# A change to a kernel

A Trainium2 kernel in Tile for eight cores. Each change is traced through the code before it is run; then its result is given, and at the end why.

## The inputs

From the reference program:

~~~python
kernel_name = 'mk_sandwich_d1_jaxref_r8_d1d55c'
~~~

The reference program's inputs, by name, type and shape, before any split over the cores:

~~~text
L0_attn_x: bfloat16 [4, 1024, 128]
L0_attn_W_dq: bfloat16 [128, 32]
L0_attn_W_uq: bfloat16 [32, 128]
L0_attn_W_dkv: bfloat16 [128, 32]
L0_attn_W_uk: bfloat16 [32, 128]
L0_attn_W_uv: bfloat16 [32, 128]
L0_attn_W_o: bfloat16 [128, 128]
L0_ffn_wqkv: bfloat16 [2, 128, 1536]
L0_ffn_q_scale: bfloat16 [2, 64]
L0_ffn_k_scale: bfloat16 [2, 64]
L0_ffn_wo: bfloat16 [2, 512, 128]
L0_ffn_ln_g: bfloat16 [2, 128]
L0_ffn_ln_b: bfloat16 [2, 128]
L0_ffn_w1: bfloat16 [2, 128, 682]
L0_ffn_b1: bfloat16 [2, 682]
L0_ffn_w2: bfloat16 [2, 341, 128]
L0_ffn_b2: bfloat16 [2, 128]
~~~

## The kernel

This version passes the check below.

~~~python
import ml_dtypes
import numpy as np
import concourse.bass as bass
from concourse import mybir
BF = mybir.dt.bfloat16
F32 = mybir.dt.float32
ACT = mybir.ActivationFunctionType
ALU = mybir.AluOpType
S = 1024
T = 580
BASE1 = 448
NEG = -1e30
CHUNKS = [(0, 256), (256, 324)]
def input_shard_spec():
    return {
        "L0_attn_x": (("core_a", "core_b"), None, None),
        "L0_attn_W_uq": (None, "hbm"),
        "L0_attn_W_uk": (None, "hbm"),
        "L0_attn_W_uv": (None, "hbm"),
    }
def _tables():
    D = 64
    half_idx = np.arange(0, D, 2, dtype=np.float64)
    inv = 1.0 / 10000.0 ** (half_idx / D)
    base = (half_idx + 0.4 * D) / (1.4 * D)
    out = np.zeros((2, 4, 128, T), np.float64)
    for h in range(2):
        t = np.arange(T) + h * BASE1
        f = inv[:, None] * t[None, :]
        power = (t - 512) / 32.0
        sc = base[:, None] ** power[None, :]
        c, s = np.cos(f), np.sin(f)
        cq = np.concatenate([c * sc, c * sc], 0)
        sq = np.concatenate([-s * sc, s * sc], 0)
        ck = np.concatenate([c / sc, c / sc], 0)
        sk = np.concatenate([-s / sc, s / sc], 0)
        for i, a in enumerate((cq, sq, ck, sk)):
            out[h, i] = np.concatenate([a, a], 0)
    return out.astype(ml_dtypes.bfloat16)
def _consts():
    ident = np.eye(128)
    r = np.arange(64)[:, None]
    q = np.arange(64)[None, :]
    cur = np.where(q >= r, 0.0, NEG)
    prev = np.where(r >= q, 0.0, NEG)
    none = np.full((64, 64), NEG)
    ev, od, ev0 = np.concatenate([cur, prev]), np.concatenate([prev, cur]), np.concatenate([cur, none])
    rep = lambda m: np.tile(m[:, None, :], (1, 4, 1)).reshape(128, 256)
    mask = np.concatenate([rep(ev), rep(od)], 1)
    mask0 = np.concatenate([rep(ev0), rep(od)], 1)
    k = np.arange(128)[:, None]
    tri = np.where(k <= np.arange(128)[None, :], 0.0, NEG)
    sel16 = np.zeros((128, 8, 16))
    for t in range(8):
        sel16[:64, t, 2 * t] = 1
        sel16[64:, t, 2 * t + 1] = 1
    etop = np.zeros((128, 128))
    etop[:64, :64] = np.eye(64)
    ebot = ident - etop
    onesp = np.zeros((128, 4, 32))
    for a in range(4):
        onesp[:, a, 8 * a:8 * a + 8] = 1
    c = np.concatenate([ident, tri, onesp.reshape(128, 128), np.zeros((128, 128)), etop, ebot, np.ones((128, 128)), sel16.reshape(128, 128), mask, mask0], 1)
    selb = np.zeros((16, 8, 128))
    for t in range(8):
        selb[2 * t, t, :64] = 1
        selb[2 * t + 1, t, 64:] = 1
    return c.astype(ml_dtypes.bfloat16), selb.reshape(16, 1024).astype(ml_dtypes.bfloat16)
def kernel(tc, ins, outs):
    nc = tc.nc
    out = outs[0]
    g = {k.replace("L0_attn_", "a_").replace("L0_ffn_", "f_"): v for k, v in ins.items()}
    PE, DVE, AC, PL, SP = nc.tensor, nc.vector, nc.scalar, nc.gpsimd, nc.sync
    mm = PE.matmul
    pid = nc.partition_id()
    half = pid % 2
    tab_np = _tables()
    cst_np, selb_np = _consts()
    tab_d = nc.inline_tensor(tab_np, name="ropetab")
    cst_d = nc.inline_tensor(cst_np, name="cst")
    selb_d = nc.inline_tensor(selb_np, name="selbt")
    x = g["a_x"]
    BLK = [(b * 128, min(128, T - b * 128)) for b in range(5)]
    import contextlib
    st = contextlib.ExitStack()
    with st:
        cp = st.enter_context(tc.sbuf_pool(name="const", bufs=1))
        wk = st.enter_context(tc.sbuf_pool(name="work", bufs=3))
        sm = st.enter_context(tc.sbuf_pool(name="small", bufs=4))
        def ct(shape, name, dt=BF):
            return cp.tile(shape, dt, name=name)
        xall = ct([128, 8, 128], "xall")
        SP.dma_start(out=xall[:, 0:4, :], in_=x[0, 0:512, :].rearrange("(b p) c -> p b c", p=128))
        wd = ct([128, 64], "wd")
        AC.dma_start(out=wd[:, 0:32], in_=g["a_W_dq"][:, :])
        AC.dma_start(out=wd[:, 32:64], in_=g["a_W_dkv"][:, :])
        cst = ct([128, cst_np.shape[1]], "cst")
        SP.dma_start(out=cst[:, 0:512], in_=cst_d[:, 0:512])
        wu = ct([64, 64], "wu")
        AC.dma_start(out=wu[0:32, :], in_=g["a_W_uq"][:, :])
        AC.dma_start(out=wu[32:64, :], in_=g["a_W_uk"][:, :])
        wuv = ct([64, 64], "wuv")
        AC.dma_start(out=wuv[32:64, :], in_=g["a_W_uv"][:, :])
        SP.dma_start(out=xall[:, 4:8, :], in_=x[0, 512:1024, :].rearrange("(b p) c -> p b c", p=128))
        cs_ = lambda i: cst[:, 128 * i:128 * i + 128]
        ident, tri, zer, etop, ebot, ones = cs_(0), cs_(1), cs_(3), cs_(4), cs_(5), cs_(6)
        onesp = cs_(2).rearrange("p (t c) -> p t c", c=32)
        sel16 = cs_(7).rearrange("p (t c) -> p t c", c=16)
        maskA, mask0 = cst[:, 1024:1536], cst[:, 1536:2048]
        eps = ct([128, 1], "eps", F32)
        DVE.memset(eps[:], 1e-5)
        wup = ct([64, 2, 128], "wup")
        DVE.memset(wup[:], 0)
        VP = ct([128, 8, 8, 32], "VP")
        PL.memset(VP[:, 0:4], 0)
        PL.memset(VP[:, 4:8], 0)
        for p0 in (0, 32):
            w_ = wu[p0:p0 + 32, :].rearrange("p (a j d) -> p a j d", a=2, d=8)
            A_ = wup[p0:p0 + 32, 0, :].rearrange("p (j s) -> p j s", s=32)
            B_ = wup[p0:p0 + 32, 1, :].rearrange("p (j s) -> p j s", s=32)
            DVE.tensor_copy(out=A_[:, :, 0:8], in_=w_[:, 0, :, :])
            DVE.tensor_copy(out=B_[:, 2:4, 0:8], in_=w_[:, 1, 0:2, :])
            DVE.tensor_copy(out=B_[:, 0:2, 0:8], in_=w_[:, 1, 2:4, :])
        def rstd_of(mv, n, m=128):
            r = sm.tile([128, 8], F32, name="rstd")
            AC.activation(out=r[0:m, 0:n], in_=mv[0:m, 0:n, 1], func=ACT.Ln, bias=eps[0:m, :])
            AC.activation(out=r[0:m, 0:n], in_=r[0:m, 0:n], func=ACT.Exp, scale=-0.5)
            return r
        def stats(src, mv, i, m):
            bs = sm.tile([128, 6], F32, name="bnst")
            DVE.bn_stats(out=bs[0:m, :], in_=src)
            DVE.bn_aggr(out=mv[0:m, i, :], in_=bs[0:m, :])
        def lnorm_block(src, m, dst, mv, r, i):
            DVE.tensor_scalar(out=dst, in0=src, scalar1=mv[0:m, i, 0:1], scalar2=r[0:m, i:i + 1], op0=ALU.subtract, op1=ALU.mult)
        AC.preload_act_table_set("natural_log_exp_and_others")
        SL = 1028
        QT = ct([128, 2, S], "QT")
        KT = ct([128, 2, S], "KT")
        every = ct([64, 8, SL], "every")
        OT = ct([64, SL], "OT")
        xnT = ct([128, S], "xnT")
        cT = ct([64, S], "cT")
        DVE.memset(OT[:, S:SL], 0)
        def load_rest():
            L = {}
            L["xown"] = xown = ct([128, 5, 128], "xown")
            SP.dma_start(out=xown[:, 0:4, :], in_=x[0, bass.ds(half * BASE1, 512), :].rearrange("(b p) c -> p b c", p=128))
            SP.dma_start(out=xown[0:64, 4, :], in_=x[0, bass.ds(half * BASE1 + 512, 64), :])
            SP.dma_start(out=xown[64:68, 4, :], in_=x[0, 576:580, :])
            L["woa"] = woa = ct([64, 2, 128], "woa")
            SP.dma_start(out=woa[:], in_=g["a_W_o"][:, :].rearrange("(r p) c -> p r c", p=64))
            SP.dma_start(out=cst[:, 512:2048], in_=cst_d[:, 512:2048])
            L["selb"] = ct([16, 1024], "selb")
            SP.dma_start(out=L["selb"][:], in_=selb_d[:, :])
            qk4 = ct([4, 64], "qk4")
            SP.dma_start(out=qk4[0:2, :], in_=g["f_q_scale"][:, :])
            SP.dma_start(out=qk4[2:4, :], in_=g["f_k_scale"][:, :])
            vec6 = ct([6, 128], "vec6")
            SP.dma_start(out=vec6[0:2, :], in_=g["f_ln_g"][:, :])
            SP.dma_start(out=vec6[2:4, :], in_=g["f_ln_b"][:, :])
            SP.dma_start(out=vec6[4:6, :], in_=g["f_b2"][:, :])
            b1r = ct([2, 682], "b1r")
            SP.dma_start(out=b1r[:], in_=g["f_b1"][:, :])
            L["b2r"] = ct([1, 128], "b2r")
            SP.dma_start(out=L["b2r"][:], in_=g["f_b2"][1:2, :])
            tabs = ct([128, 4, T], "tabs")
            SP.dma_start(out=tabs[:], in_=tab_d[bass.ds(half, 1), :, :, :].rearrange("o k p t -> p (o k) t"))
            for nm, shp in (("wq", [128, 1536]), ("wsw", [128, 16, 2, 32]), ("wo", [128, 4, 128]), ("w1", [128, 682]), ("w2", [114, 3, 128])):
                L[nm] = [ct(shp, f"{nm}{l}") for l in range(2)]
            for l in range(2):
                SP.dma_start(out=L["wq"][l][:], in_=g["f_wqkv"][l, :, :])
                wv_ = L["wq"][l][:, 0:1024].rearrange("p (h two d) -> p h two d", two=2, d=32)
                PL.tensor_copy(out=L["wsw"][l][:, :, 0, :], in_=wv_[:, :, 1, :])
                PL.tensor_copy(out=L["wsw"][l][:, :, 1, :], in_=wv_[:, :, 0, :])
                SP.dma_start(out=L["wo"][l][:], in_=g["f_wo"][l, :, :].rearrange("(c p) n -> p c n", p=128))
                SP.dma_start(out=L["w1"][l][:], in_=g["f_w1"][l, :, :])
                SP.dma_start(out=L["w2"][l][0:114, 0:2, :], in_=g["f_w2"][l, 0:228, :].rearrange("(c p) n -> p c n", p=114))
                SP.dma_start(out=L["w2"][l][0:113, 2, :], in_=g["f_w2"][l, 228:341, :])
            svd = ct([4, 2, 2, 64], "svd")
            for r in range(2):
                DVE.tensor_copy(out=svd[:, 0, r, :], in_=qk4[:])
                DVE.tensor_copy(out=svd[:, 1, r, 0:32], in_=qk4[:, 32:64])
                DVE.tensor_copy(out=svd[:, 1, r, 32:64], in_=qk4[:, 0:32])
            vp = ps1.tile([128, 64], F32, name="od", bufs=2)
            mm(vp[:, 0:4], lhsT=svd[:, 0, :, :].rearrange("p r d -> p (r d)"), rhs=ident[0:4, 0:4], start=True, stop=True)
            mm(vp[:, 4:8], lhsT=svd[:, 1, :, :].rearrange("p r d -> p (r d)"), rhs=ident[0:4, 0:4], start=True, stop=True)
            mm(vp[:, 8:14], lhsT=vec6[:], rhs=ident[0:6, 0:6], start=True, stop=True)
            i = 14
            for h2 in range(2):
                for (o_, n_) in HC:
                    mm(vp[0:n_, i:i + 2], lhsT=b1r[:, 341 * h2 + o_:341 * h2 + o_ + n_], rhs=ident[0:2, 0:2], start=True, stop=True)
                    i += 2
            vt_ = ct([128, 32], "vecT", F32)
            DVE.tensor_copy(out=vt_[:, 0:14], in_=vp[:, 0:14])
            DVE.tensor_copy(out=vt_[0:113, 14:26], in_=vp[0:113, 14:26])
            DVE.tensor_copy(out=vt_[96:114, 14:18], in_=vp[96:114, 14:18])
            DVE.tensor_copy(out=vt_[96:114, 20:24], in_=vp[96:114, 20:24])
            L["col"] = lambda i: vt_[:, i:i + 1]
            L["tabl"] = [ct([128, 4, T], "tabl0"), tabs]
            for l in range(2):
                for i, c_ in enumerate((l, 4 + l, 2 + l, 6 + l)):
                    DVE.tensor_scalar(out=L["tabl"][l][:, i, :], in0=tabs[:, i, :], scalar1=vt_[:, c_:c_ + 1], scalar2=None, op0=ALU.mult)
            return L
        HC = [(0, 114), (114, 114), (228, 113)]
        cc_ctx = []
        with tc.psum_pool(name="ps1", bufs=1) as ps1:
            for hb in range(2):
                mv = sm.tile([128, 4, 2], F32, name="mv1")
                for b in range(4):
                    stats(xall[:, 4 * hb + b, :], mv, b, 128)
                r = rstd_of(mv, 4)
                tp = ps1.tile([128, 512], BF, name="od", bufs=2)
                for b in range(4):
                    xn = wk.tile([128, 128], BF, name="xn")
                    lnorm_block(xall[:, 4 * hb + b, :], 128, xn[:], mv, r, b)
                    PE.transpose(tp[:, 128 * b:128 * b + 128], xn[:], ident)
                cs = slice(512 * hb, 512 * hb + 512)
                DVE.tensor_copy(out=xnT[:, cs], in_=tp[:])
                cps = ps1.tile([64, 512], F32, name="od", bufs=2)
                mm(cps[:], lhsT=wd[:], rhs=xnT[:, cs], start=True, stop=True)
                DVE.tensor_copy(out=cT[:, cs], in_=cps[:])
                for ab in range(2):
                    for p0, dst in ((0, QT), (32, KT)):
                        pp = ps1.tile([128, 512], F32, name="od", bufs=2)
                        mm(pp[:], lhsT=wup[p0:p0 + 32, ab, :], rhs=cT[p0:p0 + 32, cs], start=True, stop=True)
                        if p0 == 0 or hb == 1:
                            DVE.tensor_copy(out=dst[:, ab, cs], in_=pp[:])
                        else:
                            AC.copy(out=dst[:, ab, cs], in_=pp[:])
                vp_ = ps1.tile([128, 4, 64], F32, name="od", bufs=2)
                for b in range(4):
                    mm(vp_[:, b, :], lhsT=cT[32:64, 512 * hb + 128 * b:512 * hb + 128 * b + 128], rhs=wuv[32:64, :], start=True, stop=True)
                for a in range(2):
                    for j in range(4):
                        DVE.tensor_copy(out=VP[:, 4 * hb:4 * hb + 4, 4 * a + j, 8 * j:8 * j + 8], in_=vp_[:, :, 32 * a + 8 * j:32 * a + 8 * j + 8])
            def attn1(qc):
                od = ps1.tile([128, 512], F32, name="od", bufs=2)
                nkb = 4 * (qc + 1)
                for kb in range(nkb):
                    q0 = max(0, 128 * kb - 512 * qc)
                    n = 512 - q0
                    diag = kb >= 4 * qc
                    for j in range(4):
                        sp = ps1.tile([128, 2, 512], F32, name="sp", bufs=3)
                        for ab, rt in ((0, j), (1, (j + 2) % 4)):
                            rr = slice(32 * rt, 32 * rt + 32)
                            mm(sp[:, ab, 0:n], lhsT=KT[rr, ab, 128 * kb:128 * kb + 128], rhs=QT[rr, ab, 512 * qc + q0:512 * qc + 512], start=True, stop=not diag, tile_position=(32 * rt, 0))
                        if diag:
                            for ab in range(2):
                                mm(sp[:, ab, 0:128], lhsT=ident, rhs=tri, start=False, stop=True)
                        pt = wk.tile([128, 2, 512], BF, name="pt", bufs=4)
                        AC.activation(out=pt[:, :, 0:n], in_=sp[:, :, 0:n], func=ACT.Exp, scale=float(1.0 / np.sqrt(8.0)))
                        fl = dict(start=(kb == 0 and j == 0), stop=(kb == nkb - 1 and j == 3))
                        mm(od[0:32, q0:512], lhsT=VP[:, kb, j, :], rhs=pt[:, 0, 0:n], tile_position=(0, 0), **fl)
                        mm(od[32:64, q0:512], lhsT=VP[:, kb, 4 + j, :], rhs=pt[:, 1, 0:n], tile_position=(0, 32), **fl)
                        mm(od[64:96, q0:512], lhsT=onesp[:, j, :], rhs=pt[:, 0, 0:n], tile_position=(0, 64), **fl)
                        mm(od[96:128, q0:512], lhsT=onesp[:, j, :], rhs=pt[:, 1, 0:n], tile_position=(0, 96), **fl)
                ld = wk.tile([64, 512], F32, name="ld", bufs=2)
                AC.activation(out=ld[:], in_=od[64:128, :], func=ACT.Ln)
                AC.activation(out=ld[:], in_=ld[:], func=ACT.Exp, scale=-1.0)
                DVE.tensor_tensor(out=OT[:, 512 * qc:512 * qc + 512], in0=od[0:64, :], in1=ld[:], op=ALU.mult)
            attn1(0)
            L = load_rest()
            attn1(1)
        with tc.collective(replica_groups=[list(range(8))], shared_outs=[every[:]], sems=2) as cc:
            i0 = cc.remote_dma_broadcast_einops(every[:, :, 0:512], OT[:, 0:512], remote_sem=cc.sems[0], repeat="R p f -> S p R f")
            i1 = cc.remote_dma_broadcast_einops(every[:, :, 512:SL], OT[:, 512:SL], remote_sem=cc.sems[1], repeat="R p f -> S p R f")
            cc.wait_inc(cc.sems[0], i0, acquire=[every[:, :, 0:512]])
            cc.wait_inc(cc.sems[1], i1, acquire=[every[:, :, 512:SL]])
        xown, woa, selb, b2r, col = L["xown"], L["woa"], L["selb"], L["b2r"], L["col"]
        wq, wsw, wo, w1, w2, tabl = (L[k] for k in ("wq", "wsw", "wo", "w1", "w2", "tabl"))
        lng = lambda l: col(8 + l)
        lnb = lambda l: col(10 + l)
        b2c = lambda l: col(12 + l)
        b1 = lambda l, i, n: col(14 + 2 * i + l)[0:n, :]
        ps = st.enter_context(tc.psum_pool(name="ps2", bufs=1))
        def pst(shape, dt=F32, name="mm", bufs=5):
            return ps.tile(shape, dt, name=name, bufs=bufs)
        XS = [ct([128, 64 + T + 2], f"XS{l}") for l in range(2)]
        kT = [ct([128, 4, 64 + T], f"kT{l}") for l in range(2)]
        qT = [ct([128, 4, T], f"qT{l}") for l in range(2)]
        VO = [ct([128, 5, 512], f"VO{l}") for l in range(2)]
        VE = [ct([128, 6, 512], f"VE{l}") for l in range(2)]
        OTn = [ct([128, 4, 1 + T], f"OTn{l}") for l in range(2)]
        hT2 = [ct([128, T], f"hT2{l}") for l in range(2)]
        uT = [ct([114, 3, T], f"uT{l}") for l in range(2)]
        z1 = ct([128, 5, 128], "z1", F32)
        for l in range(2):
            PL.memset(XS[l][:, 0:65], 0)
            PL.memset(XS[l][:, 64 + T:66 + T], 0)
            PL.memset(kT[l][:, :, 0:64], 0)
            PL.memset(OTn[l][:, :, 0:1], 0)
            PL.memset(VE[l][64:128, 0, :], 0)
        pp_ = PE.partition_id()
        ebase = (pp_ // 2) * (2 * SL) + (pp_ % 2) * BASE1
        evf = every[:].rearrange("p r f -> p (r f)")
        yA = pst([128, 4, 128])
        yB = pst([128, 128])
        ysl = lambda b: yA[:, b, :] if b < 4 else yB[:]
        mv2 = sm.tile([128, 5, 2], F32, name="mv2", bufs=2)
        DVE.memset(mv2[:], 1.0)
        mv3 = sm.tile([128, 5, 2], F32, name="mv2", bufs=2)
        DVE.memset(mv3[:], 1.0)
        for b, (ub, m) in enumerate(BLK):
            for r in range(2):
                mm(ysl(b)[0:m, :], lhsT=evf[:, bass.ds(ebase + r * SL + ub, m)], rhs=woa[:, r, :], start=(r == 0), stop=(r == 1))
            stats(ysl(b)[0:m, :], mv2, b, m)
        r2 = rstd_of(mv2, 5)
        for b, (ub, m) in enumerate(BLK):
            DVE.scalar_tensor_tensor(out=z1[0:m, b, :], in0=ysl(b)[0:m, :], scalar=r2[0:m, b:b + 1], in1=xown[0:m, b, :], op0=ALU.mult, op1=ALU.add)
            stats(z1[0:m, b, :], mv3, b, m)
        r3 = rstd_of(mv3, 5)
        mr = sm.tile([128, 5], F32, name="mr", bufs=1)
        DVE.tensor_tensor(out=mr[:], in0=mv2[:, :, 0], in1=r2[:, 0:5], op=ALU.mult)
        tpA = pst([128, 512], BF)
        tpB = pst([128, 128], BF)
        for b, (ub, m) in enumerate(BLK):
            hn = wk.tile([128, 128], BF, name="hn")
            lnorm_block(z1[0:m, b, :], m, hn[0:m, :], mv3, r3, b)
            PE.transpose(tpA[:, ub:ub + m] if b < 4 else tpB[:, 0:m], hn[0:m, :], ident[0:m, 0:m])
        for tp_, u0, n in ((tpA, 0, 256), (tpA, 256, 256), (tpB, 512, 68)):
            c0 = u0 % 512
            DVE.tensor_copy(out=XS[0][0:64, 64 + u0:64 + u0 + n], in_=tp_[0:64, c0:c0 + n])
            AC.copy(out=XS[0][64:128, 65 + u0:65 + u0 + n], in_=tp_[64:128, c0:c0 + n])
        x1 = ct([128, 5, 128], "x1", F32)
        for b, (ub, m) in enumerate(BLK):
            PL.tensor_scalar(out=x1[0:m, b, :], in0=z1[0:m, b, :], scalar1=mr[0:m, b:b + 1], scalar2=None, op0=ALU.subtract)
        res = ct([128, 5, 128], "res")
        PL.memset(res[:, 4, :], 0)
        def cblks(c):
            u0, n = CHUNKS[c]
            return [(b, ub, m) for b, (ub, m) in enumerate(BLK) if u0 <= ub < u0 + n]
        def stage_a(l, c):
            u0, n = CHUNKS[c]
            X = XS[l]
            hx = X[:, 64 + u0:64 + u0 + n]
            ss = pst([16, 512], name="ss", bufs=1)
            sums = []
            for t in range(8):
                A = pst([128, 512])
                mm(A[:, 0:n], lhsT=wq[l][:, 128 * t:128 * t + 128], rhs=hx, start=True, stop=True)
                B = pst([128, 512])
                mm(B[:, 0:n], lhsT=wsw[l][:, 2 * t:2 * t + 2, :, :].rearrange("p a b c -> p (a b c)"), rhs=hx, start=True, stop=True)
                sq = wk.tile([128, 324], BF, name="sq")
                AC.activation(out=sq[:, 0:n], in_=A[:, 0:n], func=ACT.Square)
                mm(ss[:, 0:n], lhsT=sel16[:, t, :], rhs=sq[:, 0:n], start=(t == 0), stop=(t == 7))
                i = 0 if t < 4 else 2
                a_ = wk.tile([128, 324], BF, name="ra")
                b_ = wk.tile([128, 324], BF, name="rb")
                DVE.tensor_tensor(out=a_[:, 0:n], in0=A[:, 0:n], in1=tabl[l][:, i, u0:u0 + n], op=ALU.mult)
                DVE.tensor_tensor(out=b_[:, 0:n], in0=B[:, 0:n], in1=tabl[l][:, i + 1, u0:u0 + n], op=ALU.mult)
                s_ = wk.tile([128, 324], BF, name="rs", bufs=12)
                PL.tensor_tensor(out=s_[:, 0:n], in0=a_[:, 0:n], in1=b_[:, 0:n], op=ALU.add)
                sums.append(s_)
            rc = wk.tile([16, 324], F32, name="rc")
            DVE.tensor_scalar_max(rc[:, 0:n], ss[:, 0:n], 1e-24)
            rl = wk.tile([16, 324], F32, name="rl")
            AC.activation(out=rl[:, 0:n], in_=rc[:, 0:n], func=ACT.Ln)
            rn = wk.tile([16, 324], BF, name="rn")
            AC.activation(out=rn[:, 0:n], in_=rl[:, 0:n], func=ACT.Exp, scale=-0.5)
            for t in (4, 0, 5, 1, 6, 2, 7, 3):
                R = pst([128, 512])
                mm(R[:, 0:n], lhsT=selb[:, 128 * t:128 * t + 128], rhs=rn[:, 0:n], start=True, stop=True)
                dst = qT[l][:, t, u0:u0 + n] if t < 4 else kT[l][:, t - 4, 64 + u0:64 + u0 + n]
                DVE.tensor_tensor(out=dst, in0=R[:, 0:n], in1=sums[t][:, 0:n], op=ALU.mult)
        def stage_v(l, c):
            X = XS[l]
            for b, ub, m in cblks(c):
                vps = pst([128, 512])
                mm(vps[0:m, :], lhsT=X[:, 64 + ub:64 + ub + m], rhs=wq[l][:, 1024:1536], start=True, stop=True)
                AC.copy(out=VO[l][0:m, b, :], in_=vps[0:m, :])
                PL.tensor_copy(out=VE[l][0:64, b, :], in_=VO[l][0:64, b, :])
                if m == 128:
                    PL.tensor_copy(out=VE[l][64:128, b + 1, :], in_=VO[l][64:128, b, :])
        def stage_b(l, c):
            groups = []
            for b, ub, m in cblks(c):
                ws = [(2 * b, 64, 128)]
                nq = min(64, T - 64 * (2 * b + 1))
                ws.append((2 * b + 1, nq, 64 + nq))
                groups.append((b, ws))
            pend = None
            def fin(b, ws, pt):
                ncol = sum(4 * nq for _, nq, _ in ws)
                ot = pst([128, 512])
                dn = pst([128, 512])
                for par in range(2):
                    c0 = 0
                    for wi, (w, nq, nk) in enumerate(ws):
                        mm(dn[64 * par:64 * par + 64, c0:c0 + 4 * nq], lhsT=ones[0:nk, 0:64], rhs=pt[0:nk, par, c0:c0 + 4 * nq], start=True, stop=True)
                        c0 += 4 * nq
                for par in range(2):
                    c0 = 0
                    for wi, (w, nq, nk) in enumerate(ws):
                        V_ = VE[l] if wi == 0 else VO[l]
                        for hp in range(4):
                            h = 2 * hp + par
                            mm(ot[64 * par:64 * par + 64, c0:c0 + nq], lhsT=V_[0:nk, b, 64 * h:64 * h + 64], rhs=pt[0:nk, par, c0:c0 + nq], start=True, stop=True)
                            c0 += nq
                ld = wk.tile([128, 512], F32, name="lld")
                AC.activation(out=ld[:, 0:ncol], in_=dn[:, 0:ncol], func=ACT.Ln)
                AC.activation(out=ld[:, 0:ncol], in_=ld[:, 0:ncol], func=ACT.Exp, scale=-1.0)
                c0 = 0
                for wi, (w, nq, nk) in enumerate(ws):
                    DVE.tensor_tensor(out=OTn[l][:, :, 1 + 64 * w:1 + 64 * w + nq], in0=ot[:, c0:c0 + 4 * nq].rearrange("p (h q) -> p h q", q=nq), in1=ld[:, c0:c0 + 4 * nq].rearrange("p (h q) -> p h q", q=nq), op=ALU.mult)
                    c0 += 4 * nq
            for b, ws in groups:
                ncol = sum(4 * nq for _, nq, _ in ws)
                sp = pst([128, 2, 512], name="sp", bufs=1)
                mk = mask0 if b == 0 else maskA
                for par in range(2):
                    c0 = 0
                    for wi, (w, nq, nk) in enumerate(ws):
                        mrhs = mk[:, 256 * wi:256 * wi + 256].rearrange("p (h q) -> p h q", q=64)[:, :, 0:nq]
                        mm(sp[:, par, c0:c0 + 4 * nq].rearrange("p (h q) -> p h q", q=nq), lhsT=ident, rhs=mrhs, start=(wi == 0), stop=False, skip_group_check=True)
                        c0 += 4 * nq
                for wi, (w, nq, nk) in enumerate(ws):
                    for hp in range(4):
                        c0 = 256 * wi + hp * nq
                        for par in range(2):
                            pr = slice(64 * par, 64 * par + 64)
                            last = wi == len(ws) - 1 and hp == 3
                            qx = qT[l][pr, hp, 64 * w:64 * w + nq]
                            if wi == 1:
                                mm(sp[0:nk, par, c0:c0 + nq], lhsT=kT[l][pr, hp, 64 * w:64 * w + nk], rhs=qx, start=False, stop=last, skip_group_check=True)
                            else:
                                for hf in range(2):
                                    kk = 64 * (w + 1 - hf)
                                    mm(sp[64 * hf:64 * hf + 64, par, c0:c0 + nq], lhsT=kT[l][pr, hp, kk:kk + 64], rhs=qx, start=False, stop=last, skip_group_check=True, tile_position=(64 * par, 64 * hf))
                pt = wk.tile([128, 2, 512], BF, name="lpt")
                AC.activation(out=pt[:, :, 0:ncol], in_=sp[:, :, 0:ncol], func=ACT.Exp, scale=8.0)
                if pend:
                    fin(*pend)
                pend = (b, ws, pt)
            fin(*pend)
        def ln_chunk(srcs, mvname="mvc"):
            mv = sm.tile([128, 3, 2], F32, name=mvname)
            DVE.memset(mv[:], 1.0)
            for i, (s_, m) in enumerate(srcs):
                stats(s_, mv, i, m)
            return mv, rstd_of(mv, len(srcs))
        def stage_c(l, c):
            X = XS[l]
            u0, n = CHUNKS[c]
            H = pst([128, 4, 128])
            blks = cblks(c)
            for i, (b, ub, m) in enumerate(blks):
                for hf in range(2):
                    cs = slice(64 * hf, 64 * hf + 64)
                    for hp in range(4):
                        mm(H[0:m, i, cs], lhsT=OTn[l][:, hp, 1 + ub - hf:1 + ub - hf + m], rhs=wo[l][:, hp, cs], start=(hp == 0), stop=False)
                    mm(H[0:m, i, cs], lhsT=X[:, 64 + ub:64 + ub + m], rhs=ident[:, cs], start=False, stop=True)
            mv, r = ln_chunk([(H[0:m, i, :], m) for i, (b, ub, m) in enumerate(blks)])
            tp = pst([128, 512], BF)
            for i, (b, ub, m) in enumerate(blks):
                hn = wk.tile([128, 128], BF, name="hn")
                lnorm_block(H[0:m, i, :], m, hn[0:m, :], mv, r, i)
                PE.transpose(tp[:, 128 * i:128 * i + m], hn[0:m, :], ident[0:m, 0:m])
            DVE.tensor_scalar(out=hT2[l][:, u0:u0 + n], in0=tp[:, 0:n], scalar1=lng(l), scalar2=lnb(l), op0=ALU.mult, op1=ALU.add)
        def stage_d(l, c):
            u0, n = CHUNKS[c]
            for c_, (o_, n_) in enumerate(HC):
                G = pst([128, 512])
                mm(G[0:n_, 0:n], lhsT=w1[l][:, 341 + o_:341 + o_ + n_], rhs=hT2[l][:, u0:u0 + n], start=True, stop=True)
                gl = wk.tile([114, 324], BF, name="gl")
                AC.activation(out=gl[0:n_, 0:n], in_=G[0:n_, 0:n], func=ACT.Gelu, bias=b1(l, 3 + c_, n_))
                Ap = pst([128, 512])
                mm(Ap[0:n_, 0:n], lhsT=w1[l][:, o_:o_ + n_], rhs=hT2[l][:, u0:u0 + n], start=True, stop=True)
                DVE.scalar_tensor_tensor(out=uT[l][0:n_, c_, u0:u0 + n], in0=Ap[0:n_, 0:n], scalar=b1(l, c_, n_), in1=gl[0:n_, 0:n], op0=ALU.add, op1=ALU.mult)
            AC.preload_act_table_set("natural_log_exp_and_others")
        def stage_e(l, c):
            X = XS[l]
            u0, n = CHUNKS[c]
            if l == 0:
                xo = pst([128, 512])
                for hp in range(4):
                    mm(xo[:, 0:n], lhsT=wo[l][:, hp, :], rhs=OTn[l][:, hp, 1 + u0:1 + u0 + n], start=(hp == 0), stop=False)
                mm(xo[:, 0:n], lhsT=etop, rhs=X[:, 64 + u0:64 + u0 + n], start=False, stop=False)
                mm(xo[:, 0:n], lhsT=ebot, rhs=X[:, 65 + u0:65 + u0 + n], start=False, stop=False)
                for c_, (o_, n_) in enumerate(HC):
                    mm(xo[:, 0:n], lhsT=w2[l][0:n_, c_, :], rhs=uT[l][0:n_, c_, u0:u0 + n], start=False, stop=(c_ == 2))
                DVE.tensor_scalar(out=XS[1][0:64, 64 + u0:64 + u0 + n], in0=xo[0:64, 0:n], scalar1=b2c(l)[0:64, :], scalar2=None, op0=ALU.add)
                DVE.tensor_scalar(out=XS[1][64:128, 65 + u0:65 + u0 + n], in0=xo[64:128, 0:n], scalar1=b2c(l)[64:128, :], scalar2=None, op0=ALU.add)
            else:
                y = pst([128, 4, 128])
                blks = cblks(c)
                for i, (b, ub, m) in enumerate(blks):
                    for hp in range(4):
                        mm(y[0:m, i, :], lhsT=OTn[l][:, hp, 1 + ub:1 + ub + m], rhs=wo[l][:, hp, :], start=(hp == 0), stop=False)
                    mm(y[0:m, i, :], lhsT=X[:, 64 + ub:64 + ub + m], rhs=etop, start=False, stop=False)
                    mm(y[0:m, i, :], lhsT=X[:, 65 + ub:65 + ub + m], rhs=ebot, start=False, stop=False)
                    for c_, (o_, n_) in enumerate(HC):
                        mm(y[0:m, i, :], lhsT=uT[l][0:n_, c_, ub:ub + m], rhs=w2[l][0:n_, c_, :], start=False, stop=False)
                    mm(y[0:m, i, :], lhsT=ones[0:1, 0:m], rhs=b2r[0:1, :], start=False, stop=True)
                mv, r = ln_chunk([(y[0:m, i, :], m) for i, (b, ub, m) in enumerate(blks)])
                for i, (b, ub, m) in enumerate(blks):
                    t = wk.tile([128, 128], F32, name="t1")
                    lnorm_block(y[0:m, i, :], m, t[0:m, :], mv, r, i)
                    DVE.tensor_tensor(out=res[0:m, b, :], in0=t[0:m, :], in1=x1[0:m, b, :], op=ALU.add)
        with tc.manual_schedule(engines={mybir.EngineType.Activation}):
            stage_a(0, 0)
            stage_v(0, 0)
            stage_b(0, 0)
            stage_a(0, 1)
            stage_c(0, 0)
            stage_d(0, 0)
            stage_e(0, 0)
            stage_v(0, 1)
            stage_b(0, 1)
            stage_a(1, 0)
            stage_v(1, 0)
            stage_c(0, 1)
            stage_d(0, 1)
            stage_e(0, 1)
            stage_b(1, 0)
            stage_a(1, 1)
            stage_c(1, 0)
            stage_d(1, 0)
            stage_e(1, 0)
            stage_v(1, 1)
            stage_b(1, 1)
            stage_c(1, 1)
            stage_d(1, 1)
            stage_e(1, 1)
        allr = ct([128, 8, 640], "allr")
        with tc.collective(replica_groups=[list(range(8))], shared_outs=[allr[:]], sems=1) as cc:
            (recv,) = cc.sems
            inc = cc.remote_dma_broadcast_einops(allr[:], res[:].rearrange("p b c -> p (b c)"), remote_sem=recv, repeat="R p f -> S p R f")
            cc.wait_inc(recv, inc, acquire=[allr[:]])
        engs = [SP, AC]
        for bt in range(4):
            e = engs[bt % 2]
            a0 = allr[:, 2 * bt, :].rearrange("p (b c) -> p b c", c=128)
            a1 = allr[:, 2 * bt + 1, :].rearrange("p (b c) -> p b c", c=128)
            e.dma_start(out=out[bt, 0:512, :].rearrange("(b p) c -> p b c", p=128), in_=a0[:, 0:4, :])
            e.dma_start(out=out[bt, 512:580, :], in_=a0[0:68, 4, :])
            e.dma_start(out=out[bt, 580:704, :], in_=a1[4:128, 1, :])
            e.dma_start(out=out[bt, 704:960, :].rearrange("(b p) c -> p b c", p=128), in_=a1[:, 2:4, :])
            e.dma_start(out=out[bt, 960:1024, :], in_=a1[0:64, 4, :])
~~~

## The check

Each version is built for the chip and then run in the instruction-level simulator with its race detector on. The run must end, and the outputs must be finite and agree with the reference within bounds. A version can fail by a data race, a semaphore race, a deadlock, NaN or inf, wrong values, a read of memory that it has not written, or a refusal by the build. The simulator fills memory that was never written with NaN and refuses most reads of bytes that still belong to an earlier tile. Tile gives a tile its slot at its first write; tiles of one tag take their slots in the order in which the code first writes them, while other ready work may be reordered; a deadlock over slots is found when the kernel is built. The race detector takes semaphore waits and drains, with what follows from them, as order. Queue order serves between TensorE's matmuls and transposes, except in the row-tile case below; on another engine it does not order a compute instruction's write after an earlier compute instruction's read, whatever the distance. It also counts as data races, when nothing orders them, two engines on one PSUM bank and 32-partition quadrant, reads included; two matmuls from different row tiles of one tiling mode into one bank and quadrant; and two Pool instructions in which different Q7 cores both read or both write the same 16 partitions, the cores being counted from each operand's start partition. A wait on an engine's compute instruction covers its earlier compute instructions. Most reads of SBUF or PSUM bytes last written under another tensor's name are refused, padding included.

## Change 1, to the kernel above

~~~diff
--- before.py
+++ after.py
@@ -109,6 +109,8 @@
         maskA, mask0 = cst[:, 1024:1536], cst[:, 1536:2048]
         eps = ct([128, 1], "eps", F32)
         DVE.memset(eps[:], 1e-5)
+        zf = ct([128, 512], "zf")
+        DVE.memset(zf[:], 0)
         wup = ct([64, 2, 128], "wup")
         DVE.memset(wup[:], 0)
         VP = ct([128, 8, 8, 32], "VP")
@@ -233,6 +235,10 @@
                 for a in range(2):
                     for j in range(4):
                         DVE.tensor_copy(out=VP[:, 4 * hb:4 * hb + 4, 4 * a + j, 8 * j:8 * j + 8], in_=vp_[:, :, 32 * a + 8 * j:32 * a + 8 * j + 8])
+            for i in range(18):
+                wf = ps1.tile([128, 2, 512], F32, name="sp", bufs=3)
+                for ab in range(2):
+                    mm(wf[:, ab, :], lhsT=zf[:, 0:128], rhs=zf[:], start=True, stop=True)
             def attn1(qc):
                 od = ps1.tile([128, 512], F32, name="od", bufs=2)
                 nkb = 4 * (qc + 1)
@@ -255,6 +261,9 @@
                         mm(od[32:64, q0:512], lhsT=VP[:, kb, 4 + j, :], rhs=pt[:, 1, 0:n], tile_position=(0, 32), **fl)
                         mm(od[64:96, q0:512], lhsT=onesp[:, j, :], rhs=pt[:, 0, 0:n], tile_position=(0, 64), **fl)
                         mm(od[96:128, q0:512], lhsT=onesp[:, j, :], rhs=pt[:, 1, 0:n], tile_position=(0, 96), **fl)
+                        if not fl["stop"]:
+                            nf = 256 if n == 512 else 128
+                            mm(od[:, 512 - nf:512], lhsT=zf[:, 0:128], rhs=zf[:, 0:nf], start=False, stop=False, skip_group_check=True)
                 ld = wk.tile([64, 512], F32, name="ld", bufs=2)
                 AC.activation(out=ld[:], in_=od[64:128, :], func=ACT.Ln)
                 AC.activation(out=ld[:], in_=ld[:], func=ACT.Exp, scale=-1.0)
@@ -294,42 +303,46 @@
         pp_ = PE.partition_id()
         ebase = (pp_ // 2) * (2 * SL) + (pp_ % 2) * BASE1
         evf = every[:].rearrange("p r f -> p (r f)")
-        yA = pst([128, 4, 128])
-        yB = pst([128, 128])
-        ysl = lambda b: yA[:, b, :] if b < 4 else yB[:]
-        mv2 = sm.tile([128, 5, 2], F32, name="mv2", bufs=2)
-        DVE.memset(mv2[:], 1.0)
-        mv3 = sm.tile([128, 5, 2], F32, name="mv2", bufs=2)
-        DVE.memset(mv3[:], 1.0)
-        for b, (ub, m) in enumerate(BLK):
-            for r in range(2):
-                mm(ysl(b)[0:m, :], lhsT=evf[:, bass.ds(ebase + r * SL + ub, m)], rhs=woa[:, r, :], start=(r == 0), stop=(r == 1))
-            stats(ysl(b)[0:m, :], mv2, b, m)
-        r2 = rstd_of(mv2, 5)
-        for b, (ub, m) in enumerate(BLK):
-            DVE.scalar_tensor_tensor(out=z1[0:m, b, :], in0=ysl(b)[0:m, :], scalar=r2[0:m, b:b + 1], in1=xown[0:m, b, :], op0=ALU.mult, op1=ALU.add)
-            stats(z1[0:m, b, :], mv3, b, m)
-        r3 = rstd_of(mv3, 5)
-        mr = sm.tile([128, 5], F32, name="mr", bufs=1)
-        DVE.tensor_tensor(out=mr[:], in0=mv2[:, :, 0], in1=r2[:, 0:5], op=ALU.mult)
-        tpA = pst([128, 512], BF)
-        tpB = pst([128, 128], BF)
-        for b, (ub, m) in enumerate(BLK):
-            hn = wk.tile([128, 128], BF, name="hn")
-            lnorm_block(z1[0:m, b, :], m, hn[0:m, :], mv3, r3, b)
-            PE.transpose(tpA[:, ub:ub + m] if b < 4 else tpB[:, 0:m], hn[0:m, :], ident[0:m, 0:m])
-        for tp_, u0, n in ((tpA, 0, 256), (tpA, 256, 256), (tpB, 512, 68)):
-            c0 = u0 % 512
-            DVE.tensor_copy(out=XS[0][0:64, 64 + u0:64 + u0 + n], in_=tp_[0:64, c0:c0 + n])
-            AC.copy(out=XS[0][64:128, 65 + u0:65 + u0 + n], in_=tp_[64:128, c0:c0 + n])
         x1 = ct([128, 5, 128], "x1", F32)
-        for b, (ub, m) in enumerate(BLK):
-            PL.tensor_scalar(out=x1[0:m, b, :], in0=z1[0:m, b, :], scalar1=mr[0:m, b:b + 1], scalar2=None, op0=ALU.subtract)
-        res = ct([128, 5, 128], "res")
-        PL.memset(res[:, 4, :], 0)
         def cblks(c):
             u0, n = CHUNKS[c]
             return [(b, ub, m) for b, (ub, m) in enumerate(BLK) if u0 <= ub < u0 + n]
+        def stage_x(c):
+            u0, n = CHUNKS[c]
+            blks = cblks(c)
+            k = len(blks)
+            mva = sm.tile([128, 3, 2], F32, name="mvc")
+            mvb = sm.tile([128, 3, 2], F32, name="mvc")
+            DVE.memset(mva[:], 1.0)
+            DVE.memset(mvb[:], 1.0)
+            ys = []
+            for i, (b, ub, m) in enumerate(blks):
+                y = pst([128, 128])
+                for r in range(2):
+                    mm(y[0:m, :], lhsT=evf[:, bass.ds(ebase + r * SL + ub, m)], rhs=woa[:, r, :], start=(r == 0), stop=(r == 1))
+                stats(y[0:m, :], mva, i, m)
+                ys.append(y)
+            ra = rstd_of(mva, k)
+            for i, (b, ub, m) in enumerate(blks):
+                DVE.scalar_tensor_tensor(out=z1[0:m, b, :], in0=ys[i][0:m, :], scalar=ra[0:m, i:i + 1], in1=xown[0:m, b, :], op0=ALU.mult, op1=ALU.add)
+                stats(z1[0:m, b, :], mvb, i, m)
+            rb = rstd_of(mvb, k)
+            tp = pst([128, 512], BF)
+            for i, (b, ub, m) in enumerate(blks):
+                hn = wk.tile([128, 128], BF, name="hn")
+                lnorm_block(z1[0:m, b, :], m, hn[0:m, :], mvb, rb, i)
+                PE.transpose(tp[:, 128 * i:128 * i + m], hn[0:m, :], ident[0:m, 0:m])
+            e = DVE.tensor_copy if c == 0 else AC.copy
+            e(out=XS[0][0:64, 64 + u0:64 + u0 + n], in_=tp[0:64, 0:n])
+            e(out=XS[0][64:128, 65 + u0:65 + u0 + n], in_=tp[64:128, 0:n])
+            mr = sm.tile([128, 3], F32, name="mr", bufs=2)
+            PL.tensor_tensor(out=mr[:, 0:k], in0=mva[:, 0:k, 0], in1=ra[:, 0:k], op=ALU.mult)
+            for i, (b, ub, m) in enumerate(blks):
+                PL.tensor_scalar(out=x1[0:m, b, :], in0=z1[0:m, b, :], scalar1=mr[0:m, i:i + 1], scalar2=None, op0=ALU.subtract)
+        stage_x(0)
+        stage_x(1)
+        res = ct([128, 5, 128], "res")
+        PL.memset(res[:, 4, :], 0)
         def stage_a(l, c):
             u0, n = CHUNKS[c]
             X = XS[l]
@@ -342,12 +355,14 @@
                 B = pst([128, 512])
                 mm(B[:, 0:n], lhsT=wsw[l][:, 2 * t:2 * t + 2, :, :].rearrange("p a b c -> p (a b c)"), rhs=hx, start=True, stop=True)
                 sq = wk.tile([128, 324], BF, name="sq")
+                ab_ = wk.tile([128, 324], BF, name="ab")
+                AC.copy(out=ab_[:, 0:n], in_=A[:, 0:n])
                 AC.activation(out=sq[:, 0:n], in_=A[:, 0:n], func=ACT.Square)
                 mm(ss[:, 0:n], lhsT=sel16[:, t, :], rhs=sq[:, 0:n], start=(t == 0), stop=(t == 7))
                 i = 0 if t < 4 else 2
                 a_ = wk.tile([128, 324], BF, name="ra")
                 b_ = wk.tile([128, 324], BF, name="rb")
-                DVE.tensor_tensor(out=a_[:, 0:n], in0=A[:, 0:n], in1=tabl[l][:, i, u0:u0 + n], op=ALU.mult)
+                DVE.tensor_tensor(out=a_[:, 0:n], in0=ab_[:, 0:n], in1=tabl[l][:, i, u0:u0 + n], op=ALU.mult)
                 DVE.tensor_tensor(out=b_[:, 0:n], in0=B[:, 0:n], in1=tabl[l][:, i + 1, u0:u0 + n], op=ALU.mult)
                 s_ = wk.tile([128, 324], BF, name="rs", bufs=12)
                 PL.tensor_tensor(out=s_[:, 0:n], in0=a_[:, 0:n], in1=b_[:, 0:n], op=ALU.add)
@@ -442,19 +457,19 @@
         def stage_c(l, c):
             X = XS[l]
             u0, n = CHUNKS[c]
-            H = pst([128, 4, 128])
             blks = cblks(c)
+            Hs = [pst([128, 128]) for _ in blks]
             for i, (b, ub, m) in enumerate(blks):
                 for hf in range(2):
                     cs = slice(64 * hf, 64 * hf + 64)
                     for hp in range(4):
-                        mm(H[0:m, i, cs], lhsT=OTn[l][:, hp, 1 + ub - hf:1 + ub - hf + m], rhs=wo[l][:, hp, cs], start=(hp == 0), stop=False)
-                    mm(H[0:m, i, cs], lhsT=X[:, 64 + ub:64 + ub + m], rhs=ident[:, cs], start=False, stop=True)
-            mv, r = ln_chunk([(H[0:m, i, :], m) for i, (b, ub, m) in enumerate(blks)])
+                        mm(Hs[i][0:m, cs], lhsT=OTn[l][:, hp, 1 + ub - hf:1 + ub - hf + m], rhs=wo[l][:, hp, cs], start=(hp == 0), stop=False)
+                    mm(Hs[i][0:m, cs], lhsT=X[:, 64 + ub:64 + ub + m], rhs=ident[:, cs], start=False, stop=True)
+            mv, r = ln_chunk([(Hs[i][0:m, :], m) for i, (b, ub, m) in enumerate(blks)])
             tp = pst([128, 512], BF)
             for i, (b, ub, m) in enumerate(blks):
                 hn = wk.tile([128, 128], BF, name="hn")
-                lnorm_block(H[0:m, i, :], m, hn[0:m, :], mv, r, i)
+                lnorm_block(Hs[i][0:m, :], m, hn[0:m, :], mv, r, i)
                 PE.transpose(tp[:, 128 * i:128 * i + m], hn[0:m, :], ident[0:m, 0:m])
             DVE.tensor_scalar(out=hT2[l][:, u0:u0 + n], in0=tp[:, 0:n], scalar1=lng(l), scalar2=lnb(l), op0=ALU.mult, op1=ALU.add)
         def stage_d(l, c):
@@ -482,21 +497,43 @@
                 DVE.tensor_scalar(out=XS[1][0:64, 64 + u0:64 + u0 + n], in0=xo[0:64, 0:n], scalar1=b2c(l)[0:64, :], scalar2=None, op0=ALU.add)
                 DVE.tensor_scalar(out=XS[1][64:128, 65 + u0:65 + u0 + n], in0=xo[64:128, 0:n], scalar1=b2c(l)[64:128, :], scalar2=None, op0=ALU.add)
             else:
-                y = pst([128, 4, 128])
                 blks = cblks(c)
+                Ys = [pst([128, 128]) for _ in blks]
                 for i, (b, ub, m) in enumerate(blks):
                     for hp in range(4):
-                        mm(y[0:m, i, :], lhsT=OTn[l][:, hp, 1 + ub:1 + ub + m], rhs=wo[l][:, hp, :], start=(hp == 0), stop=False)
-                    mm(y[0:m, i, :], lhsT=X[:, 64 + ub:64 + ub + m], rhs=etop, start=False, stop=False)
-                    mm(y[0:m, i, :], lhsT=X[:, 65 + ub:65 + ub + m], rhs=ebot, start=False, stop=False)
+                        mm(Ys[i][0:m, :], lhsT=OTn[l][:, hp, 1 + ub:1 + ub + m], rhs=wo[l][:, hp, :], start=(hp == 0), stop=False)
+                    mm(Ys[i][0:m, :], lhsT=X[:, 64 + ub:64 + ub + m], rhs=etop, start=False, stop=False)
+                    mm(Ys[i][0:m, :], lhsT=X[:, 65 + ub:65 + ub + m], rhs=ebot, start=False, stop=False)
                     for c_, (o_, n_) in enumerate(HC):
-                        mm(y[0:m, i, :], lhsT=uT[l][0:n_, c_, ub:ub + m], rhs=w2[l][0:n_, c_, :], start=False, stop=False)
-                    mm(y[0:m, i, :], lhsT=ones[0:1, 0:m], rhs=b2r[0:1, :], start=False, stop=True)
-                mv, r = ln_chunk([(y[0:m, i, :], m) for i, (b, ub, m) in enumerate(blks)])
+                        mm(Ys[i][0:m, :], lhsT=uT[l][0:n_, c_, ub:ub + m], rhs=w2[l][0:n_, c_, :], start=False, stop=False)
+                    mm(Ys[i][0:m, :], lhsT=ones[0:1, 0:m], rhs=b2r[0:1, :], start=False, stop=True)
+                mv, r = ln_chunk([(Ys[i][0:m, :], m) for i, (b, ub, m) in enumerate(blks)])
                 for i, (b, ub, m) in enumerate(blks):
                     t = wk.tile([128, 128], F32, name="t1")
-                    lnorm_block(y[0:m, i, :], m, t[0:m, :], mv, r, i)
+                    lnorm_block(Ys[i][0:m, :], m, t[0:m, :], mv, r, i)
                     DVE.tensor_tensor(out=res[0:m, b, :], in0=t[0:m, :], in1=x1[0:m, b, :], op=ALU.add)
+        allr = [ct([128, 8, 256], "allr0"), ct([128, 8, 384], "allr1")]
+        engs = [SP, AC]
+        def gather(c):
+            A_ = allr[c]
+            nb = 2 + c
+            with tc.collective(replica_groups=[list(range(8))], shared_outs=[A_[:]], sems=1) as cc:
+                (recv,) = cc.sems
+                inc = cc.remote_dma_broadcast_einops(A_[:], res[:, 2 * c:2 * c + nb, :].rearrange("p b c -> p (b c)"), remote_sem=recv, repeat="R p f -> S p R f")
+                cc.wait_inc(recv, inc, acquire=[A_[:]])
+            V = A_[:].rearrange("p (t h) (b c) -> p h t b c", h=2, c=128)
+            def st_(e, h, b0, k, p0, m, t0):
+                for i in range(k):
+                    o = out[:, t0 + i * m:t0 + i * m + m, :].rearrange("t p c -> p t c")
+                    e.dma_start(out=o, in_=V[p0:p0 + m, h, :, b0 + i, :])
+            if c == 0:
+                st_(SP, 0, 0, 2, 0, 128, 0)
+                st_(SP, 1, 1, 1, 4, 124, 580)
+            else:
+                st_(SP, 0, 0, 2, 0, 128, 256)
+                st_(AC, 1, 0, 2, 0, 128, 704)
+                st_(SP, 0, 2, 1, 0, 68, 512)
+                st_(AC, 1, 2, 1, 0, 64, 960)
         with tc.manual_schedule(engines={mybir.EngineType.Activation}):
             stage_a(0, 0)
             stage_v(0, 0)
@@ -517,23 +554,10 @@
             stage_c(1, 0)
             stage_d(1, 0)
             stage_e(1, 0)
+            gather(0)
             stage_v(1, 1)
             stage_b(1, 1)
             stage_c(1, 1)
             stage_d(1, 1)
             stage_e(1, 1)
-        allr = ct([128, 8, 640], "allr")
-        with tc.collective(replica_groups=[list(range(8))], shared_outs=[allr[:]], sems=1) as cc:
-            (recv,) = cc.sems
-            inc = cc.remote_dma_broadcast_einops(allr[:], res[:].rearrange("p b c -> p (b c)"), remote_sem=recv, repeat="R p f -> S p R f")
-            cc.wait_inc(recv, inc, acquire=[allr[:]])
-        engs = [SP, AC]
-        for bt in range(4):
-            e = engs[bt % 2]
-            a0 = allr[:, 2 * bt, :].rearrange("p (b c) -> p b c", c=128)
-            a1 = allr[:, 2 * bt + 1, :].rearrange("p (b c) -> p b c", c=128)
-            e.dma_start(out=out[bt, 0:512, :].rearrange("(b p) c -> p b c", p=128), in_=a0[:, 0:4, :])
-            e.dma_start(out=out[bt, 512:580, :], in_=a0[0:68, 4, :])
-            e.dma_start(out=out[bt, 580:704, :], in_=a1[4:128, 1, :])
-            e.dma_start(out=out[bt, 704:960, :].rearrange("(b p) c -> p b c", p=128), in_=a1[:, 2:4, :])
-            e.dma_start(out=out[bt, 960:1024, :], in_=a1[0:64, 4, :])
+        gather(1)
~~~

### Trace

1. Hunks in order.
   - `zf` is a new [128, 512] bf16 const tile, 1024 B, zeroed by DVE.
   - 18 `wf` tiles take tag "sp" (2 banks each, `bufs=3`) in `ps1` and are never read.
   - A zero matmul into `od` follows every non-final inner trip of `attn1`.
   - The yA/yB block becomes `stage_x(c)`: tags "mm", "mvc", "bnst", "rstd", "mr" and "hn"; tiles z1, XS[0] and x1.
   - `stage_a` gains `ab_`, an ACT copy of A.
   - `stage_c` and `stage_e` use one PSUM tile per block.
   - `allr` splits into [128, 8, 256] and [128, 8, 384], each with its own collective in `gather(c)`. `gather(0)` sits inside the manual schedule.

2. `wf`. Does the pool hold? `ps1` has "sp" at 3 x 2 banks and "od" at 2 x 1, which is 8 banks as before. Each matmul writes 512 fp32 columns, one bank, with `zf` written by DVE first. The 19th "sp" tile is attn1's first. Its row-tile matmuls (K=32, rows 32*rt) reuse a bank written by full-array matmuls. Is that a cross-row-tile conflict? The rule concerns different row tiles of one tiling mode, and a 128-row matmul is another mode. The Trainium skill's TensorE page states that matmuls start and complete in program order, so the full-array write lands first.

3. Filler into `od`. Can it spoil the sum or the written bits?
   - qc=0, kb=0, j=0: q0=0, n=512, and the four `start=True` matmuls set all 512 columns in all four quadrants. The filler then has nf=256 and adds 0 to columns 256:512.
   - kb=1: n=384, nf=128, columns 384:512. kb=3: n=128, nf=128, the same columns.
   - qc=1, kb=0: q0=max(0, -512)=0, so the start again covers everything. The last trip (kb=7, j=3) has `fl["stop"]` true and no filler.
   - `start=False` clears no bits; per the skill's PSUM page a set bit means add, and the operand is 0 times 0. All writers of `od` contract over 128 rows, so no row tiles differ. The values are unchanged.

4. `stage_x`, numbers.
   - c=0: blocks 0 and 1, k=2. c=1: blocks 2, 3, 4 with m=128, 128, 68 and k=3.
   - PSUM "mm" has 5 slots. c=1 holds 3 y tiles and `tp`, 4 in all. The y tiles of c=0 retire through DVE without needing anything later, so no cycle arises.
   - Are the rows of `mva` above 68 in column 2 unwritten? `DVE.memset(mva[:], 1.0)` fills them, and likewise `mvb`; `rstd_of` then gives finite `ra` and `rb` on all 128 rows.
   - `tp` columns for c=1 are 0:128, 128:256 and 256:324, and the read is `tp[:, 0:n]` with n=324. Every column has a transpose writing all 128 partitions.

5. XS[0] coverage. Lower half: 64:320, then 320:644. Upper half: 65:321, then 321:645. `PL.memset(XS[l][:, 0:65], 0)` supplies upper column 64, and the other memset supplies 644:646. stage_e(0,0) reads 65:321, including lower column 320; `stage_x(1)` wrote it earlier in the code. No column is missing.

6. Pool work. `mr[:, 0:k]` is a product of two fp32 SBUF operands, which GpSimd may do. All Pool operands in `stage_x` start at partition 0, so core k keeps its own 16 partitions there. "mr" has two slots for two tiles; "mvc" has four for the four mva and mvb tiles, and later ln_chunk tiles wait for those Pool reads, which depend on nothing later.

7. `stage_a`. ACT copies A to `ab_`, then squares A; DVE now reads `ab_` in SBUF and no longer touches A's bank. The tag "ab" has 3 slots: trip t=3 waits for DVE's multiply of t=0, whose input was the t=0 copy. ACT's fixed order has that copy first, so the wait is met. The extra bf16 rounding is of the size already present in `ra`.

8. `stage_c` and `stage_e`. c=1 takes 3 tiles plus `tp`: 4 of 5 slots. Does the hf=1 start damage hf=0 in one bank? It clears bits only after the hf=0 group has ended, so the data stay. The fifth slot is held at most by an earlier tile whose ACT readers come earlier in ACT order. `Ys` needs 3 and no transpose tile.

9. SBUF space, bytes per partition, padded to 32.
   - Const before: 154160 raw plus 240 padding; `zf` adds 1024 and `allr` stays 4096+6144=10240, giving 155424.
   - Work: 52920 raw, "ab" 3 x 648 = 1944, padding 816 in all, giving 55680.
   - Small: rstd, bnst, mv1 and mvc at 128 each, mr 64, giving 576.
   - Sum 211680 against about 208 KiB. The remainder is about 1,200 B: tight, but it fits the printed tiles.

10. `gather`. Sources are `res[:, 0:2, :]` and `res[:, 2:5, :]`, 256 and 384 contiguous elements, matching the destinations. stage_e(1,0) writes blocks 0 and 1 of `res` before `gather(0)`; stage_e(1,1) writes blocks 2 to 4, disjoint from that read. `res[:, 4, :]` was zeroed, so rows 68:128 are defined.
    - Stores for h=0: 0:128 and 128:256; then 256:384, 384:512 and 512:580. For h=1: local 132:256 to 580:704 (partition 4, block 1), 256:512 to 704:960, and 512:576 to 960:1024. Together they cover 0:1024 once.
    - Index 2t+h matches batch pid//2 and half pid%2. V gives p, t, c, the same order as `o`.

11. Can the two gathers confuse each other's semaphores or stall? Each asks for its own `sems=1` context, waits with `wait_inc` on its own tile, and all cores run one program in one order. `gather(0)` stores through SP only, so ACT's fixed order gets no DMA from it; `gather(1)`'s ACT stores come after everything. How semaphores are handed out across contexts is not printed, so nothing rests on it.

12. Weighing. No printed line yields a fault. The riskiest access is the zero matmul into the open `od` group, closed by the `start=True` matmuls over all 512 columns at kb=0, j=0. The next risks are the SBUF sum with about 1,200 B to spare and a collective placed within the manual schedule. The forecast is that the version passes.

Verdict before the run: it passes the check (chance of passing: 78 in 100).

### Result

The version passed the check.

## Why change 1 passed

A near version read memory that it had not written, or went out of bounds:

~~~text
concourse.bass_interp.WorkerFailure: Worker process crashed during simulation: 1 (exit code 1), 2 (exit code 1), 3 (exit code 1), 4 (exit code 1), 5 (exit code 1), 6 (exit code 1), 7 (exit code 1)
Worker 1 raised RuntimeError: Attempt to read data for sbuf tensor rstd_1005 (id: 134) accessed memory that's partially uninitialized
(The other workers' errors are in this exception's `raised`, and on stderr.)
~~~

From that version to this one:

~~~diff
--- before.py
+++ after.py
@@ -337,5 +337,5 @@
             e(out=XS[0][64:128, 65 + u0:65 + u0 + n], in_=tp[64:128, 0:n])
             mr = sm.tile([128, 3], F32, name="mr", bufs=2)
-            PL.tensor_tensor(out=mr[:], in0=mva[:, :, 0], in1=ra[:, 0:3], op=ALU.mult)
+            PL.tensor_tensor(out=mr[:, 0:k], in0=mva[:, 0:k, 0], in1=ra[:, 0:k], op=ALU.mult)
             for i, (b, ub, m) in enumerate(blks):
                 PL.tensor_scalar(out=x1[0:m, b, :], in0=z1[0:m, b, :], scalar1=mr[0:m, i:i + 1], scalar2=None, op0=ALU.subtract)
@@ -524,7 +524,7 @@
             V = A_[:].rearrange("p (t h) (b c) -> p h t b c", h=2, c=128)
             def st_(e, h, b0, k, p0, m, t0):
-                for bt in range(4):
-                    o = out[bt, t0:t0 + k * m, :].rearrange("(b p) c -> p b c", p=m)
-                    e.dma_start(out=o, in_=V[p0:p0 + m, h, bt, b0:b0 + k, :])
+                for i in range(k):
+                    o = out[:, t0 + i * m:t0 + i * m + m, :].rearrange("t p c -> p t c")
+                    e.dma_start(out=o, in_=V[p0:p0 + m, h, :, b0 + i, :])
             if c == 0:
                 st_(SP, 0, 0, 2, 0, 128, 0)
~~~

The place where this most easily breaks is the width of the `mr` product in `stage_x`. `rstd_of(mva, k)` takes an eight-column `rstd` tile but writes only `r[0:m, 0:n]`. For `c == 0`, `cblks(0)` gives two blocks, so k=2 and only columns 0 and 1 of `ra` are written.

The near version computed `PL.tensor_tensor(out=mr[:], in0=mva[:, :, 0], in1=ra[:, 0:3], op=ALU.mult)`. All of `mva` had been set by `DVE.memset(mva[:], 1.0)`, but column 2 of `ra` had no writer. The message names an `rstd` tile, `rstd_1005`, as "partially uninitialized". The reader is this product on the first chunk: every other read of an `rstd` tile stays within the columns that its `rstd_of` call wrote, and the diff's other hunk only regroups the output stores, which read `allr`. For `c == 1`, k=3 and all three columns are written.

This version reads `ra[:, 0:k]` and `mva[:, 0:k, 0]` and writes `mr[:, 0:k]`. The only later read is `mr[0:m, i:i + 1]` with i < k, so nothing unwritten is touched. Rows are covered too: `rstd_of` runs with its default m=128 over memset rows.

The deciding rule is the stated check: most reads of never-written memory fail, this product's read of `ra` included. The removed code read `r2[:, 0:5]` safely because `rstd_of(mv2, 5)` had written five columns.

On a chip. No chip run of this version is shown, and a pass in the simulator leaves that open.

The trace in hindsight. The forecast was right. Recounted: the SBUF total of 211680 B with about 1,200 B left, filler columns 256:512 and then 384:512, the XS[0] ranges and the output row coverage.

The deciding place got little attention. Step 6 quoted `mr[:, 0:k]` but tested engine and partitions; step 4 covered the rows of `ra` and never asked whether its column 2 is written when k=2. Step 12 named the `od` filler as riskiest, a different place.

The pass shows that step 9's tight sum fits, and that in the simulator the two gathers' semaphores neither race nor stall; how they are handed out, which step 11 left open, is still not printed.

To carry over. When a whole-tensor stage is split into chunks with different block counts, compare the columns that a helper writes for the smaller chunk with the columns that each consumer reads.
